# A change to a kernel

A Trainium2 kernel in raw Bass. Each change is traced through the code before it is run; then its result is given, and at the end why.

## The inputs

From the reference program:

~~~python
kernel_name = 'mk_perceiver_d2_seqx_r8_4eccc6'
~~~

The reference program's inputs, by name, type and shape:

~~~text
x: float32 [8, 32, 256]
ctx_2048: float32 [8, 512, 256]
mask_BxS2_bk0: bool [8, 512]
L0_attn_norm_w: float32 [256]
L0_attn_norm_b: float32 [256]
L0_attn_x_proj_w: float32 [256, 256]
L0_attn_dt_proj_w: float32 [256, 128]
L0_attn_dt_proj_b: float32 [256]
L0_attn_A_log: float32 [256, 64]
L0_attn_D_param: float32 [256]
L0_attn_out_proj_w: float32 [256, 256]
L0_ffn_gate_w: float32 [256, 64]
L0_ffn_bias: float32 [64]
L0_ffn_w_gate: float32 [64, 256, 96]
L0_ffn_w_up: float32 [64, 256, 96]
L0_ffn_w_down: float32 [64, 96, 256]
L0_ffn_ws_gate: float32 [256, 96]
L0_ffn_ws_up: float32 [256, 96]
L0_ffn_ws_down: float32 [96, 256]
L1_xattn_Wq: float32 [256, 256]
L1_xattn_bq: float32 [256]
L1_xattn_Wkv: float32 [256, 512]
L1_xattn_bkv: float32 [512]
L1_xattn_Wp: float32 [256, 256]
L1_xattn_bp: float32 [256]
L1_attn_W_in: float32 [1024, 256]
L1_attn_conv_w: float32 [512, 1, 4]
L1_attn_conv_b: float32 [512]
L1_attn_W_out: float32 [256, 512]
L1_attn_W_mlp1: float32 [1024, 256]
L1_attn_W_mlp2: float32 [256, 1024]
L1_ffn_gate_weight: float32 [16, 256]
L1_ffn_w_gate: float32 [16, 256, 176]
L1_ffn_w_up: float32 [16, 256, 176]
L1_ffn_w_down: float32 [16, 176, 256]
L1_ffn_ws_gate: float32 [256, 352]
L1_ffn_ws_up: float32 [256, 352]
L1_ffn_ws_down: float32 [352, 256]
~~~

## The kernel

This version passes the check below. Parts that the changes do not touch are left out, as marked.

~~~python
import concourse.bass as bass
from concourse import mybir
from contextlib import ExitStack
F32 = mybir.dt.float32
BF16 = mybir.dt.bfloat16
F16 = mybir.dt.float16
I32 = mybir.dt.int32
ALU = mybir.AluOpType
ACT = mybir.ActivationFunctionType
AX = mybir.AxisListType
ds = bass.ds
P = 128
B, L, D = 8, 32, 256
T = B * L
TC = T // P
KC = D // P
S = 512
NK = B * S
NKC = NK // P
LN_EPS = 1e-5
NEG = 1e30
ROUND = 12582912.0
N = 64
RANK = 128
# ... lines 25 to 35 left out
DC = 3
# ... lines 37 to 39 left out
RMAX = bass.bass_isa.ReduceOp.absmax
H, HD = 16, 16
INNER = 512
CONV = 4
MLP = 4 * D
class Steps:
    def __init__(self, eng, sem):
        self.eng, self.sem, self.n = eng, sem, 0
    def __call__(self, ins):
        self.n += 1
        ins.then_inc(self.sem, 1)
        self.eng.wait_ge(self.sem, self.n)
class LayerNorm:
    def __init__(self, nc, sb, sem, name):
        self.nc = nc
        self.stats = sb(name + "_stats", [P, TC, 6], F32)
        self.mv = sb(name + "_mean_var", [P, TC, 2], F32)
        self.ve = sb(name + "_var_eps", [P, TC], F32)
        self.std = sb(name + "_std", [P, TC], F32)
        self.rstd = sb(name + "_rstd", [P, TC], F32)
        self.var_ready = sem(name + "_var_ready")
        self.std_ready = sem(name + "_std_ready")
    def vector(self, dve, step, out, in_, done=None, each=None):
# ... lines 63 to 80 left out
        if each is not None:
            return
        if done is None:
            step(last)
        else:
            last.then_inc(done, 1)
    def scalar(self, act):
        act.wait_ge(self.var_ready, 1)
        self.nc.scalar.activation(self.std[:, :], self.ve[:, :], ACT.Sqrt).then_inc(self.std_ready, 1)
def transpose_tokens(nc, psum_bank, src, ident):
    out = psum_bank.rearrange("p (k t) -> p k t", k=KC)
    for t in range(TC):
        for k in range(KC):
            last = nc.tensor.transpose(out[:, k, t * P:(t + 1) * P], src[:, t, k * P:(k + 1) * P], ident[:, :])
    return last
def keep_warm(nc, g, bank, count, width=4):
    moving = g["onesb"][:, :].unsqueeze(1).to_broadcast([P, width, P])
    for _ in range(count):
        nc.tensor.matmul(bank[:, 0:width * P].rearrange("p (a b) -> p a b", a=width), g["identb"][:, :], moving,
                         start=True, stop=True)
def scope(nc):
    ctx = ExitStack()
    def sb(name, shape, dt=F32):
        return ctx.enter_context(nc.sbuf_tensor(name, shape, dt))
    def banks(name):
        return ctx.enter_context(nc.psum_tensor(name, [P, 8, 512], F32))
    def sem(name):
        return ctx.enter_context(nc.semaphore(name))
    return ctx, sb, banks, sem
def setup_stage(nc, d, g, sb, sem):
    g["x"] = sb("x_residual", [P, TC, D])
# ... lines 112 to 114 left out
    g["onesb"] = sb("ones_bf16", [P, P], BF16)
    g["before"] = sb("before_bf16", [P, P], BF16)
    g["zeros"] = sb("zeros", [P, P])
    g["w0_early"] = sb("w0_early", [P, 2, SLOT0])
# ... lines 119 to 123 left out
def xattn0_stage(nc, d, g):
    ctx, sb, banks, sem = scope(nc)
    x, ident, identb = g["x"], g["ident"], g["identb"]
    with ctx:
# ... lines 128 to 159 left out
        with nc.Block() as block:
            @block.sync
            def _(sp):
                sp.dma_start(x[:, :, :], d["x"].rearrange("(t p) c -> p t c", p=P)).then_inc(g["x_in"], 16)
                sp.dma_start(mask_i[:, :, :], d["mask"]).then_inc(mask_in, 16)
                for t in range(TC):
                    half = slice(t * NK // TC, (t + 1) * NK // TC)
                    sp.dma_start(ctxT[:, :, half], d["ctxT"][:, :, half]).then_inc(ctxT_in[t], 16)
                for t in range(TC):
                    half = slice(t * NKC // TC, (t + 1) * NKC // TC)
                    sp.dma_start(ctxk[:, half, :], d["ctx"][:, half, :]).then_inc(ctx_in[t], 16)
                sp.dma_start(g["shared0"][:, :], d["shared0"]).then_inc(g["shared_in"][0], 16)
                for s in range(2):
                    sp.dma_start(g["w0_early"][:, s, :], d["w0"][s]).then_inc(g["w0_in"][s], 16)
            @block.gpsimd
            def _(pool):
                for m in (ident, identb, g["zeros"]):
                    nc.gpsimd.memset(m[:, :], 0.0).then_inc(consts, 1)
                for m in (g["ones"], g["onesb"], g["before"]):
                    nc.gpsimd.memset(m[:, :], 1.0).then_inc(consts, 1)
                pool.wait_ge(consts, 6)
                for m in (ident, identb):
                    nc.gpsimd.affine_select(out=m[:, :], in_=m[:, :], compare_op=ALU.not_equal, fill=1.0, base=0,
                                            pattern=[[-1, P]], channel_multiplier=1).then_inc(consts, 1)
                nc.gpsimd.affine_select(out=g["before"][:, :], in_=g["before"][:, :], compare_op=ALU.is_gt, fill=0.0,
                                        base=0, pattern=[[1, P]], channel_multiplier=-1).then_inc(consts, 1)
                pool.wait_ge(consts, 9)
# ... lines 187 to 252 left out
def scan_stage(nc, d, g):
    ctx, sb, banks, sem = scope(nc)
    x, ident = g["x"], g["ident"]
    DCH = D // P
    NT = 4
    TILES = N // NT
    UN = 4
    EDGES = (0, 2 * NT, N // 2, 13 * NT, N)
    with ctx:
# ... lines 262 to 265 left out
        A = sb("b_A", [P, DCH, N])
# ... lines 267 to 325 left out
        def tiles_of(eng, body):
            for c in range(DCH):
                base = c * TILES
                with eng.Fori(0, TILES // UN - 1) as i:
                    for s in range(UN):
                        body(c, i * UN + s, i * UN + (base + s), s, True)
                for s in range(UN):
                    n = TILES - UN + s
                    body(c, n, base + n, s, s < UN - 2)
        def diagonal(eng, done, t, lo, hi):
            axes = [P, hi - lo, P]
            eng.tensor_tensor(bdiag[t][:, lo:hi, :], ident[:, :].unsqueeze(1).to_broadcast(axes),
                              bc[:, t, lo:hi].unsqueeze(2).to_broadcast(axes), ALU.mult).then_inc(done, 1)
        with nc.Block() as block:
            @block.sync
            def _(sp):
                for dst, name in ((xpT, "xprojT"), (dtwT, "dtwT"), (cols, "cols0"), (A, "A_log"), (outwT, "outwT")):
                    sp.dma_start(dst[:], d[name]).then_inc(w_in, 16)
                sp.wait_ge(cT_ready, 1)
                sp.dma_start(d["c_scratch"], cT[:, :]).then_inc(cT_stored, 16)
                sp.wait_ge(cT_stored, 16)
                src = d["c_scratch"].rearrange("(g n) t -> g (n t)", n=NT)
                for q in range(4):
                    part = slice(q * TILES // 4, (q + 1) * TILES // 4)
                    sp.dma_start(cb[:, part, :], src[part, :].partition_broadcast(P)).then_inc(cb_in, 16)
                    sp.wait_ge(cb_in, 16 * (q + 1))
            @block.gpsimd
            def _(pool):
# ... lines 354 to 362 left out
                def scale_by_c(c, n, m, s, more):
                    if c == 0 and s == 0:
                        pool.wait_ge(cb_in, n * (16 // UN) + 16)
                    pool.wait_ge(h_ready, m + (UN + 1))
                    hv = h[s][:, :].rearrange("p (t n q) -> p t n q", t=TC, n=NT)
                    cv = cb[:, ds(n, 1), :].rearrange("p o (n t q) -> p (o t) n q", t=TC, n=NT)
                    nc.gpsimd.tensor_tensor(hv, hv, cv, ALU.mult).then_inc(hc_ready, 1)
# ... lines 370 to 413 left out
                def scan(c, n, m, s, more):
                    dve.wait_ge(u_ready, m + 1)
                    dve.wait_ge(dA_ready, m * NT + NT)
                    dve.wait_ge(y_added, m + 1)
                    nc.vector.tensor_tensor_scan(h[s][:, :], dA[s % 2][:, :], ps[:, 2 * (s % 2):2 * (s % 2) + 2, :]
                                                 .rearrange("p a b -> p (a b)"), 0.0, ALU.mult, ALU.add).then_inc(h_ready, 1)
                def pair(c, n, m, s):
                    dve.wait_ge(hc_ready, m + 1)
                    hv = h[s][:, :].rearrange("p (t n q) -> p t n q", t=TC, n=NT)
                    nc.vector.tensor_tensor(hv[:, :, 0:NT // 2], hv[:, :, 0:NT // 2], hv[:, :, NT // 2:NT],
                                            ALU.add).then_inc(pair_ready, 1)
                def scan_ahead(c, n, m, s, more):
                    if more:
                        scan(c, n + 1, m + 1, (s + 1) % UN, True)
                    pair(c, n, m, s)
# ... lines 429 to 467 left out
                def decay(c, n, m, s, more):
                    act.wait_ge(h_ready, m + (UN - 1))
                    out = dA[s % 2][:, :].rearrange("p (t n b l) -> p t n b l", t=TC, n=NT, l=L)
                    src = dtT[:, c, :].rearrange("p (t b l) -> p t b l", t=TC, l=L)[:, :, :, 1:L]
                    for j in range(NT):
                        nc.scalar.activation(out[:, :, j, :, 1:L], src, ACT.Exp,
                                             scale=A[:, c, ds(n * NT + j, 1)]).then_inc(dA_ready, 1)
                tiles_of(act, decay)
            @block.tensor
            def _(pe):
# ... lines 478 to 511 left out
                def drive(c, n, m, s):
                    for t in range(TC):
                        last = nc.tensor.matmul(ps[:, 2 * (s % 2) + t, :], dtx[:, t, c * P:(c + 1) * P],
                                                bdiag[t][:, ds(n * NT, NT), :], start=True, stop=True)
                    last.then_inc(u_ready, 1)
                def sum_states(c, n, m, s, more):
                    if more:
                        pe.wait_ge(h_ready, m + (UN + 1))
                        nxt = c, n + 2
                        if isinstance(n, int) and n + 2 >= TILES:
                            nxt = c + 1, n + 2 - TILES
                        drive(*nxt, m + 2, s)
# ... lines 524 to 554 left out
class Moe:
    def __init__(self, name, groups, per, width, shared, unroll):
        self.name, self.groups, self.per, self.width = name, groups, per, width
        self.shared, self.unroll = shared, unroll
    def parts(self, w, width):
        n = KC * width
        return (w[:, 0:n].rearrange("p (k f) -> p k f", k=KC), w[:, n:2 * n].rearrange("p (k f) -> p k f", k=KC),
                w[:, 2 * n:].rearrange("p (c m) -> p c m", m=D))
MOE0 = Moe("c", NG0, EPG0, W0, F0, 4)
MOE1 = Moe("f", NG1, EPG1, W1, W1, 1)
def row_chunks(width):
    return [(c, min(P, width - c * P)) for c in range(-(-width // P))]
def route0(nc, dve, step, r, sem_logits, sem_sel, sem_count, g):
    dve.wait_ge(sem_logits, 1)
# ... lines 569 to 597 left out
def route1_logits(nc, dve, step, r, sem_max):
    dve.wait_ge(r.logits_ready, 1)
    step(nc.vector.tensor_reduce(r.nmax[:, :], r.logits_psum, AX.X, ALU.max, negate=True))
    step(nc.vector.tensor_tensor(r.scores[:, :, :], r.logits_psum,
                                 r.nmax[:, :].unsqueeze(2).to_broadcast([P, TC, E1]), ALU.add))
    nc.vector.tensor_copy(r.logit[:, :, :], r.scores[:, :, :]).then_inc(sem_max, 1)
def route1(nc, dve, step, r, sem_exp, g):
    dve.wait_ge(sem_exp, 1)
    step(nc.vector.tensor_reduce(r.sum[:, :], r.scores[:, :, :], AX.X, ALU.add))
    step(nc.vector.reciprocal(r.sum[:, :], r.sum[:, :]))
    step(nc.vector.tensor_tensor(r.ext[:, :, 0:E1], r.scores[:, :, :],
                                 r.sum[:, :].unsqueeze(2).to_broadcast([P, TC, E1]), ALU.mult))
    for t in range(TC):
        step(nc.vector.max(r.top[:, t, :], r.ext[:, t, :]))
        step(nc.vector.match_replace(r.rep[:, t, :], r.top[:, t, :], r.ext[:, t, :], -1.0))
    step(nc.vector.tensor_tensor(r.sel[:, :, :], r.rep[:, :, 0:E1], r.ext[:, :, 0:E1], ALU.not_equal))
    step(nc.vector.tensor_tensor(r.w[:, :, :], r.sel[:, :, :], r.ext[:, :, 0:E1], ALU.mult))
class Space:
    pass
def moe_stage(nc, d, g, moe):
# ... lines 618 to 622 left out
    W, UN = moe.width, moe.unroll
    rc = row_chunks(W)
    rc_shared = row_chunks(moe.shared)
    with ctx:
# ... lines 627 to 659 left out
        GU = [[ps[:, 2 * t + u, :] for u in range(2)] for t in range(TC)]
        AT = [ps[:, 4 + t, :] for t in range(TC)]
        ACC = [ps[:, 6 + t, 0:D] for t in range(TC)]
# ... lines 663 to 686 left out
        def half_steps(eng, body):
            rounds = moe.groups // UN
            with eng.Fori(0, rounds - 1) as i:
                for s in range(UN):
                    for t in range(TC):
                        body(i * UN + s, s, t, i * (2 * UN) + (2 + 2 * s + t), i, False)
            for s in range(UN):
                grp = (rounds - 1) * UN + s
                for t in range(TC):
                    body(grp, s, t, 2 + 2 * grp + t, rounds - 1, s == UN - 1)
        with nc.Block() as block:
            @block.sync
            def _(sp):
                sp.dma_start(gate_w[:, :, :], d[f"gate{nm}"]).then_inc(small_in, 16)
                if first:
                    sp.dma_start(r.bias[:, :], d["bias0"]).then_inc(small_in, 16)
                    for s in range(2, UN):
                        sp.dma_start(slots[s], d["w0"][s]).then_inc(g["w0_in"][s], 16)
                    with sp.Fori(0, moe.groups // UN - 1) as i:
                        for s in range(UN):
                            sp.wait_ge(down_done, i * (2 * UN) + (4 + 2 * s))
                            sp.dma_start(slots[s].unsqueeze(1), d["w0"][ds(i * UN + (UN + s), 1), :, :]
                                         .rearrange("o p f -> p o f")).then_inc(g["w0_in"][s], 16)
            @block.gpsimd
            def _(pool):
                nc.gpsimd.memset(r.ext[:, :, experts:], NEG).then_inc(pads_ready, 1)
                if first:
                    nc.gpsimd.memset(r.gext[:, :, G0:], NEG).then_inc(pads_ready, 1)
                    for spent in g["spent"]:
                        pool.sem_clear(spent)
# ... lines 717 to 733 left out
                def weigh(grp, s, t, q, i, end):
                    dve.wait_ge(silu_ready, q + 1)
                    nc.vector.tensor_tensor(prod[t][:, :], silu[t][:, :], GU[t][1][:, 0:W], ALU.mult).then_inc(prod_ready, 1)
                    dve.wait_ge(prod_ready, q - 1)
                    dve.wait_ge(aT_psum, q - 1)
                    wv = r.w[:, t, ds(grp * moe.per, moe.per)].unsqueeze(2).to_broadcast([P, moe.per, W // moe.per])
                    nc.vector.tensor_tensor(a[t][:, :].rearrange("p (e f) -> p e f", e=moe.per),
                                            prod[t][:, :].rearrange("p (e f) -> p e f", e=moe.per), wv,
                                            ALU.mult).then_inc(a_ready, 1)
# ... lines 743 to 747 left out
            def _(act):
# ... lines 749 to 763 left out
                def copy_aT(t, q, rows):
                    act.wait_ge(aT_psum, q + 1)
                    av = AT[t].rearrange("p (c m) -> p c m", m=P)
                    full = [c for c, k in rows if k == P]
                    if full:
                        last = nc.scalar.activation(aT[t][:, 0:len(full), :], av[:, 0:len(full), :], ACT.Copy)
                    if len(full) < len(rows):
                        c, k = rows[-1]
                        last = nc.scalar.activation(aT[t][0:k, c, :], av[0:k, c, :], ACT.Copy)
                    last.then_inc(aT_ready, 1)
                def silu_of(t, q):
                    act.wait_ge(gu_ready, q + 1)
                    nc.scalar.activation(silu[t][:, :], GU[t][0][:, 0:W], ACT.Silu).then_inc(silu_ready, 1)
# ... lines 777 to 779 left out
                def half(grp, s, t, q, i, end):
                    act.wait_ge(down_done, q - 1)
                    copy_aT(t, q, rc)
                    if not end:
                        silu_of(t, q + 2)
                half_steps(act, half)
            @block.tensor
            def _(pe):
# ... lines 788 to 797 left out
                def gate_up(t, parts, width):
                    for u in range(2):
                        for k in range(KC):
                            last = nc.tensor.matmul(GU[t][u][:, 0:width], xnT[:, k, t * P:(t + 1) * P], parts[u][:, k, :],
                                                    start=(k == 0), stop=(k == KC - 1))
                    last.then_inc(gu_ready, 1)
                def turn(t, q, rows):
                    pe.wait_ge(a_ready, q + 1)
                    for c, k in rows:
                        last = nc.tensor.transpose(AT[t][0:k, c * P:(c + 1) * P], a[t][:, c * P:c * P + k], ident[:, :])
                    last.then_inc(aT_psum, 1)
                def down(t, q, rows, parts, start, stop):
                    pe.wait_ge(aT_ready, q + 1)
                    for c, k in rows:
                        last = nc.tensor.matmul(ACC[t], aT[t][0:k, c, :], parts[2][0:k, c, :], start=(start and c == 0),
                                                stop=(stop and c == rows[-1][0]), skip_group_check=True)
                    last.then_inc(down_done, 1)
                def weights(grp, s):
                    if first:
                        return moe.parts(slots[s], W)
                    return [v.rearrange("p o k f -> p (o k) f") for v in (
                        g["w1"][:, ds(grp, 1), 0:KC * W].rearrange("p o (k f) -> p o k f", k=KC),
                        g["w1"][:, ds(grp, 1), KC * W:2 * KC * W].rearrange("p o (k f) -> p o k f", k=KC),
                        g["w1"][:, ds(grp, 1), 2 * KC * W:].rearrange("p o (k f) -> p o k f", k=DC))]
                def arrived(s, rnd):
                    if first:
                        pe.wait_ge(g["w0_in"][s], rnd * 16 + 16)
# ... lines 825 to 837 left out
                if first:
                    pe.wait_ge(sel_ready, 1)
                    for t in range(TC):
                        if t:
                            nc.tensor.matmul(r.count_psum[:, t, :], g["onesb"][:, :], r.selb[:, 0, :], start=True, stop=False)
                        last = nc.tensor.matmul(r.count_psum[:, t, :], g["before"][:, :], r.selb[:, t, :],
                                                start=(t == 0), stop=True)
                    last.then_inc(count_ready, 1)
                def half(grp, s, t, q, i, end):
                    turn(t, q, rc)
                    if not end:
                        if t == 0:
                            arrived((s + 1) % UN, i + (1 if s == UN - 1 else 0))
                        gate_up(t, weights(grp + 1, (s + 1) % UN), W)
                    down(t, q, rc, weights(grp, s), False, end)
                half_steps(pe, half)
K_PARTS = 3
KPS = 2
def layer1_memory(nc, d, g, sb, sem):
    g["v"] = sb("v", [P, NKC, D])
    g["vam"] = sb("v_absmax", [P, D])
    g["qs"] = sb("qs", [P, TC, H, 100], BF16)
    g["kT_stored"] = [sem(f"kT_stored{s}") for s in range(2)]
    g["w_inT"] = sb("w_inT", [P, KC, 2 * INNER])
    g["w_inT_in"] = sem("w_inT_in")
def layer1_experts(nc, d, g, sb, sem):
    g["w1"] = sb("w1", [P, NG1, SLOT1])
    g["shared1"] = sb("shared1", [P, SLOT1])
    g["w1_in"] = sem("w1_in")
PRODUCTS = ((0, 0), (0, 1), (0, 2), (1, 0), (1, 1), (2, 0))
QROWS = len(PRODUCTS) * HD
def quantize_queries(nc, step, src, scaled, out, rest, s, rs, absmax, qs, done):
# ... lines 870 to 877 left out
    def columns(part):
        by_row = qs[:, :, :, 0:QROWS].rearrange("p t h (e j) -> p (t h) e j", j=len(PRODUCTS))
        return [by_row[:, :, :, j] for j, (pq, _) in enumerate(PRODUCTS) if pq == part]
    def part_to(src_, part):
        for c in columns(part):
            step(nc.vector.tensor_copy(c, src_))
        return columns(part)[0]
    p0 = part_to(q3, 0)
    step(nc.vector.tensor_tensor(r3, q3, p0, ALU.subtract))
# ... lines 887 to 889 left out
def kv_stage(nc, d, g):
    ctx, sb, banks, sem = scope(nc)
    x, ident, identb = g["x"], g["ident"], g["identb"]
    STEPS = NKC // KPS
    KEYS = KPS * P
    with ctx:
# ... lines 896 to 943 left out
        CH = 5
        def all_steps(eng, body):
            for s in range(2):
                body(s, s, 0, True)
            with eng.Fori(1, STEPS // 2 - 1) as i:
                for s in range(2):
                    body(i * 2 + s, s, i, True)
            for s in range(2):
                body(STEPS - 2 + s, s, STEPS // 2 - 1, False)
        def psum_kv(s, part):
            return ps[:, 2 * s + part, :].rearrange("p (c n) -> p c n", n=D)
        psT = [ps[:, 4 + 2 * s:6 + 2 * s, :].rearrange("p a b -> p (a b)").bitcast(BF16)[:, 0:K_PARTS * KC * KEYS]
               .rearrange("p (q n) -> p q n", n=KEYS) for s in range(2)]
        with nc.Block() as block:
# ... lines 958 to 964 left out
                def load(m, s, i, more):
                    if more:
                        ahead = m * KEYS + 2 * KEYS
                        if not isinstance(m, int):
                            ahead = sp.snap(ahead)
                        sp.wait_ge(kv_psum, m + 1)
                        sp.dma_start(cT[s][:, :, :], d["ctxT"][:, :, ds(ahead, KEYS)]).then_inc(cT_in[s], 16)
                all_steps(sp, load)
            @block.vector
            def _(dve):
# ... lines 975 to 985 left out
                def copy_turned(m, s, i):
                    dve.wait_ge(kT_psum, m + 3)
                    dve.wait_ge(kT_ready, m + 2)
                    dve.wait_ge(kT_stored[s], i * 16 + 16)
                    nc.vector.tensor_copy(kT[s][:, :, :], psT[s]).then_inc(kT_ready, 1)
                def quantize_keys(m, s, i, more):
# ... lines 992 to 1005 left out
                    nc.vector.tensor_tensor(kq[s][:, :, :].rearrange("p c (h e) -> p (c h) e", e=HD), i3,
                                            sc[:, :].unsqueeze(2).to_broadcast([P, KPS * H, HD]), ALU.mult).then_inc(kq_ready, 1)
                    if isinstance(m, int) and m == STEPS - 1:
                        dve.wait_ge(part2_ready, m)
                        dve.wait_ge(part0_ready, m + 1)
# ... lines 1011 to 1028 left out
            def _(pool):
# ... lines 1030 to 1036 left out
                def split(m, s, i, more):
                    if isinstance(m, int) and m == STEPS - 1:
                        return
                    pool.wait_ge(part0_ready, m + 1)
                    nc.gpsimd.tensor_tensor(rest[s][:, :, :], kq[s][:, :, :], parts[s][:, 0], ALU.subtract).then_inc(rest_ready, 1)
                    pool.wait_ge(part1_ready, m + 1)
                    nc.gpsimd.tensor_tensor(parts[s][:, 2], rest[s][:, :, :], parts[s][:, 1], ALU.subtract).then_inc(part2_ready, 1)
                all_steps(pool, split)
            @block.scalar
            def _(act):
# ... lines 1047 to 1064 left out
                def copy_values(m, s):
                    act.wait_ge(kv_psum, m + 1)
                    nc.scalar.activation(v[:, ds(m * KPS, KPS), :], psum_kv(s, 1), ACT.Copy).then_inc(v_read, 1)
                def copy_turned(m, s, i):
                    act.wait_ge(kT_psum, m + 3)
                    act.wait_ge(kT_stored[s], i * 16 + 16)
                    nc.scalar.activation(kT[s][:, :, :], psT[s], ACT.Copy).then_inc(kT_ready, 1)
                def store(m, s):
                    act.wait_ge(kT_ready, m + 3)
                    act.dma_start(g["kT_store"][:, :, ds(m * KEYS, KEYS)], kT[s][:, :, :]).then_inc(kT_stored[s], 16)
                def split(m, s, i, more):
# ... lines 1076 to 1078 left out
                    if more or s == 0:
                        copy_values(m + 1, 1 - s)
                    before = not (isinstance(m, int) and m == 0)
                    final = isinstance(m, int) and m == STEPS - 1
                    if before and not final:
                        copy_turned(m - 1, 1 - s, i - 1 + s)
                    act.wait_ge(rest_ready, m + 3)
                    nc.scalar.activation(parts[s][:, 1], rest[s][:, :, :], ACT.Copy).then_inc(part1_ready, 1)
                    if before:
                        store(m - 1, 1 - s)
                for s in range(2):
                    act.sem_inc(kT_stored[s], 16)
                copy_values(0, 0)
                all_steps(act, split)
                store(STEPS - 1, 1)
                act.wait_ge(v_read, STEPS + 2)
            @block.tensor
            def _(pe):
                pe.sem_inc(kT_psum, 2)
                keep_warm(nc, g, ps[:, 7, :], 10)
                pe.wait_ge(xn_ready, 1)
                transpose_tokens(nc, ps[:, 4, :], xn, ident).then_inc(xnT_psum, 1)
                pe.wait_ge(xnT_ready, 1)
                pe.wait_ge(w_in, 48)
                for t in range(TC):
                    for k in range(KC):
                        last = nc.tensor.matmul(ps[:, 5, t * D:(t + 1) * D], xnT[:, k, t * P:(t + 1) * P], wq[:, k, :],
                                                start=(k == 0), stop=(k == KC - 1))
                last.then_inc(q_psum, 1)
                def project(m, s, i):
                    pe.wait_ge(cT_in[s], i * 16 + 16)
                    pe.wait_ge(k_read, m + 1)
                    pe.wait_ge(v_read, m + 1)
                    for part in range(2):
                        cols = slice(part * D, (part + 1) * D)
                        for j in range(KPS):
                            for k in range(KC):
                                nc.tensor.matmul(psum_kv(s, part)[:, j, :], cT[s][:, k, j * P:(j + 1) * P], wkv[:, k, cols],
                                                 start=(k == 0), stop=False)
                            last = nc.tensor.matmul(psum_kv(s, part)[:, j, :], g["onesb"][0:K_PARTS * 32, :],
                                                    bias_rows[:, cols], start=False, stop=True)
                    last.then_inc(kv_psum, 1)
                def turn(m, s, i, more):
                    if more:
                        project(m + 2, s, i + 1)
                    else:
                        pe.wait_ge(k_read, STEPS + 1)
                        keep_warm(nc, g, ps[:, 0, :], 12 if s == 0 else 6)
                    pe.wait_ge(part2_ready, m + 1)
                    pe.wait_ge(kT_ready, m + 1)
                    for q in range(K_PARTS):
                        for k in range(KC):
                            for j in range(KPS):
                                last = nc.tensor.transpose(psT[s][:, q * KC + k, j * P:(j + 1) * P],
                                                           parts[s][:, q, j, k * P:(k + 1) * P], identb[:, :])
                    last.then_inc(kT_psum, 1)
                pe.wait_ge(bias_ready, 3 * K_PARTS)
                for s in range(2):
                    project(s, s, 0)
                all_steps(pe, turn)
LOG255 = 5.541263545158426
HALF_ULP_ONE = 1024.0
def xattn1_stage(nc, d, g):
    ctx, sb, banks, sem = scope(nc)
    x, ident, identb = g["x"], g["ident"], g["identb"]
    QT = 4
    QUARTER = NK // QT
    CPQ = QUARTER // P
    APH = TC * QT
    HPB = 4
    LOADED = 16 * len(PRODUCTS)
    BY_DMA = (0,)
    BY_PE = tuple(j for j in range(APH) if j // QT not in BY_DMA)
    EVEN = tuple(j for j in BY_PE if j % 2 == 0)
    ODD = tuple(j for j in BY_PE if j % 2 == 1)
    RING = tuple(j for j in BY_PE if j < 2) + ("values",) + tuple(j for j in BY_PE if j >= 2)
    TURN_BANK = 6
    with ctx:
        wp = sb("d_wp", [P, KC, D])
        bp = sb("d_bp", [P, D])
        spent = g["w0_early"][:, :, :].rearrange("p s f -> p (s f)")
        qs = g["qs"]
        qT = sb("d_qT", [P, H, T], BF16)
        kst = [sb(f"d_kst{s}", [QROWS, NK], BF16) for s in range(2)]
        ident16 = sb("d_ident_f16", [P, P], F16)
        nm = sb("d_nmax", [P, TC, H, QT])
        zp = sb("d_zpart", [P, TC, H, QT])
        mb = sb("d_mm_log255", [P, TC, H, QT])
        log255 = sb("d_log255", [P, QT])
        rz = sb("d_rz", [P, TC, H])
        dm = sb("d_dm", [P, TC, H, QT])
        lift = [sb(f"d_lift{t}", [P, QT]) for t in range(TC)]
        e = [sb(f"d_e{j}", [P, QUARTER])[:, :] for j in range(4)] \
            + [spent[:, j * QUARTER:(j + 1) * QUARTER] for j in range(4)]
        r = [sb(f"d_rounded{t}", [P, NK], F16) for t in range(TC)]
        pT = [sb(f"d_probsT{s}", [P, TC, NKC, P], F16) for s in range(2)]
        unlift = sb("d_minus_1024", [P, P], F16)
        vall = sb("d_v_absmax", [P, D])
        sv = sb("d_v_scale", [P, D])
        rsv = sb("d_v_rscale", [P, D])
        vhf = [sb(f"d_vh_scaled{s}", [P, NKC, HD]) for s in range(2)]
        vh = [sb(f"d_vh{s}", [P, NKC, HD], F16) for s in range(2)]
        o = sb("d_o", [P, TC, D])
        oT = sb("d_oT", [P, KC, T])
        ps = banks("d_psum")
        flat = ps[:, :, :].rearrange("p a b -> p (a b)")
        flatb = flat.bitcast(BF16)
        chain = sem("d_dve_chain")
        w_in = sem("d_w_in")
        k_in = [sem(f"d_k_in{s}") for s in range(2)]
        ident_ready = sem("d_ident_ready")
        qT_psum = sem("d_qT_psum")
        qTa_ready = sem("d_qTa_ready")
        qTv_ready = sem("d_qTv_ready")
        scores_ready = sem("d_scores_ready")
        nm_ready = sem("d_nm_ready")
        mb_ready = sem("d_mb_ready")
        e_ready = sem("d_e_ready")
        lift_ready = sem("d_lift_ready")
        r_ready = sem("d_r_ready")
        turn_psum = sem("d_turn_psum")
        turned_in = [sem(f"d_turned_in{t}") for t in range(TC)]
        even_copied = sem("d_even_copied")
        odd_copied = sem("d_odd_copied")
        av_done = sem("d_av_done")
        vall_ready = sem("d_vall_ready")
        rsv_ready = sem("d_rsv_ready")
        vhf_ready = sem("d_vhf_ready")
        vh_ready = sem("d_vh_ready")
        o_ready = sem("d_o_ready")
        dm_ready = sem("d_dm_ready")
        de_ready = sem("d_de_ready")
        o_scaled = sem("d_o_scaled")
        oT_psum = sem("d_oT_psum")
        oT_ready = sem("d_oT_ready")
        out_psum = sem("d_out_psum")
        def rounds(body):
            for m in range(H + 2):
                body(m)
        def quarter(m, j):
            slot = (m * APH + j) % 3
            return flat[:, slot * QUARTER:(slot + 1) * QUARTER]
        def turn_bank(m, use):
            return TURN_BANK + (m * len(RING) + RING.index(use)) % 2
        def turn_tile(m, j):
            return ps[:, turn_bank(m, j), :].bitcast(F16)
        def head_cols(h):
            return slice(h * HD, (h + 1) * HD)
        def tile_of(a, j):
            t, f = j // QT, j % QT
            return a[t][:, f * QUARTER:(f + 1) * QUARTER]
        with nc.Block() as block:
            @block.sync
            def _(sp):
# ... lines 1233 to 1235 left out
                def load_keys(row, s):
                    for j, (_, pk) in enumerate(PRODUCTS):
                        sp.dma_start(kst[s][j:QROWS:len(PRODUCTS), :], parts[pk, row:row + HD, :]).then_inc(k_in[s], 16)
                for s in range(2):
                    load_keys(s * HD, s)
# ... lines 1241 to 1243 left out
                def turn_unit(m, t):
                    sp.wait_ge(r_ready, m * APH + (t + 1) * QT)
                    if m >= 2:
                        sp.wait_ge(av_done, m + 1)
                    sp.dma_start_transpose(pT[m % 2][:, t, :, :], r[t][:, :]).then_inc(turned_in[t], 16)
                for m in range(H):
                    if 0 in BY_DMA:
                        turn_unit(m, 0)
                    if m + 2 < H:
                        sp.wait_ge(scores_ready, m * APH + APH)
                        load_keys((m + 2) * HD, m % 2)
                    if 1 in BY_DMA:
                        turn_unit(m, 1)
            @block.gpsimd
            def _(pool):
# ... lines 1259 to 1261 left out
                def scale_values(m, s):
                    cols = slice(m * HD, (m + 1) * HD)
                    if m >= 2:
                        pool.wait_ge(vh_ready, m - 1)
                    nc.gpsimd.tensor_tensor(vhf[s][:, :, :], g["v"][:, :, cols],
                                            rsv[:, cols].unsqueeze(1).to_broadcast([P, NKC, HD]), ALU.mult).then_inc(vhf_ready, 1)
                def round_head(m, s):
                    scale_values(m, s)
                    for j in range(APH):
                        t, f = j // QT, j % QT
                        pool.wait_ge(lift_ready, m * TC + (t + 1))
                        pool.wait_ge(e_ready, m * APH + (j + 1))
                        if m >= 1 and j in BY_PE:
                            pool.wait_ge(turn_psum, (m - 1) * len(BY_PE) + BY_PE.index(j) + 1)
                        elif m >= 1 and f == 0:
                            pool.wait_ge(turned_in[t], m * 16)
                        nc.gpsimd.tensor_scalar(tile_of(r, j), e[j], lift[t][:, f:f + 1], HALF_ULP_ONE, ALU.mult,
                                                ALU.add).then_inc(r_ready, 1)
# ... lines 1280 to 1282 left out
            def _(dve):
# ... lines 1284 to 1292 left out
                def value_scale():
                    dve.wait_ge(vall_ready, 1)
                    step(nc.vector.tensor_scalar(sv[:, :], vall[:, :], 1.0 / 127.0, 1e-8, ALU.mult, ALU.max))
                    nc.vector.reciprocal(rsv[:, :], sv[:, :]).then_inc(rsv_ready, 1)
                def search(m, j):
                    t, f = j // QT, j % QT
                    dve.wait_ge(scores_ready, m * APH + (j + 1))
                    nc.vector.tensor_reduce(nm[:, t, m:m + 1, f:f + 1], quarter(m, j).unsqueeze(1), AX.X, ALU.max,
                                            negate=True).then_inc(nm_ready, 1)
                    if f == QT - 1:
                        dve.wait_ge(nm_ready, m * APH + (j + 1))
                        nc.vector.tensor_tensor_scan(mb[:, t, m, :], nm[:, t, m, :], log255[:, :], NEG, ALU.min,
                                                     ALU.add).then_inc(mb_ready, 1)
                def copy_even(m, j):
                    t, f = j // QT, j % QT
                    dve.wait_ge(turn_psum, m * len(BY_PE) + (BY_PE.index(j) + 1 - len(BY_PE)))
                    if 3 <= m < H + 2:
                        dve.wait_ge(av_done, m)
                    nc.vector.tensor_scalar(pT[1 - m % 2][:, t, f * CPQ:(f + 1) * CPQ, :].rearrange("p c q -> p (c q)"),
                                            turn_tile(m, j), -HALF_ULP_ONE, None, ALU.add).then_inc(even_copied, 1)
                def finish(m):
                    dve.wait_ge(av_done, m + 1)
                    nc.vector.tensor_copy(o[:, :, head_cols(m - 2)], ps[:, turn_bank(m, "values"), 0:TC * HD]
                                          .rearrange("p (t e) -> p t e", t=TC)).then_inc(o_ready, 1)
                def round_values(m):
                    s = m % 2
                    dve.wait_ge(vhf_ready, m + 1)
                    if 2 <= m < H:
                        dve.wait_ge(av_done, m + 1)
                    nc.vector.tensor_scalar(vh[s][:, :, :], vhf[s][:, :, :], ROUND, ROUND, ALU.add, ALU.subtract)\
                      .then_inc(vh_ready, 1)
                def vector_head(m):
                    for j in range(APH):
                        if m < H:
                            search(m, j)
                        if m == 0 and j == 2:
                            value_scale()
                        if j in EVEN and 1 <= m < H + 1:
                            copy_even(m, j)
                        if j == 2 and 2 <= m < H + 2:
                            finish(m)
                        if j == 5 and m < H:
                            round_values(m)
                rounds(vector_head)
# ... lines 1337 to 1342 left out
                step(nc.vector.reciprocal(rz[:, :, :], rz[:, :, :]))
                dve.wait_ge(o_ready, H)
                o4 = o[:, :, :].rearrange("p t (h e) -> p t h e", e=HD)
                step(nc.vector.tensor_tensor(o4, o4, rz[:, :, :].unsqueeze(3).to_broadcast([P, TC, H, HD]), ALU.mult))
                nc.vector.tensor_tensor(o[:, :, :], o[:, :, :], sv[:, :].unsqueeze(1).to_broadcast([P, TC, D]),
                                        ALU.mult).then_inc(o_scaled, 1)
                dve.wait_ge(w_in, 32)
                step(nc.vector.tensor_tensor(x[:, :, :], x[:, :, :], bp[:, :].unsqueeze(1).to_broadcast([P, TC, D]), ALU.add))
                dve.wait_ge(out_psum, 1)
                step(nc.vector.tensor_tensor(x[:, :, :], x[:, :, :], ps[:, 1, :].rearrange("p (t c) -> p t c", t=TC), ALU.add))
            @block.scalar
            def _(act):
                act.preload_act_table(ACT.Exp)
                for b in (0, 2):
                    act.wait_ge(qT_psum, b + 1)
                    nc.scalar.activation(qT[0:QROWS, b * HPB:(b + 1) * HPB, :],
                                         flatb[0:QROWS, b * HPB * T:(b + 1) * HPB * T]
                                         .rearrange("p (h t) -> p h t", h=HPB), ACT.Copy).then_inc(qTa_ready, 1)
                def exps(m, j):
                    t, f = j // QT, j % QT
                    act.wait_ge(nm_ready, m * APH + (j + 1))
                    if 1 <= m < H:
                        act.wait_ge(r_ready, m * APH + (j + 1 - APH))
                    nc.scalar.activation(e[j].unsqueeze(1), quarter(m, j).unsqueeze(1), ACT.Exp, bias=nm[:, t, m:m + 1, f],
                                         accum_out=zp[:, t, m:m + 1, f]).then_inc(e_ready, 1)
                    if f == QT - 1:
                        act.wait_ge(mb_ready, m * TC + (t + 1))
                        nc.scalar.activation(lift[t][:, :].unsqueeze(1), nm[:, t, m:m + 1, :], ACT.Exp, scale=-1.0,
                                             bias=mb[:, t, m:m + 1, QT - 1]).then_inc(lift_ready, 1)
                def copy_odd(m, j):
                    t, f = j // QT, j % QT
                    act.wait_ge(turn_psum, m * len(BY_PE) + (BY_PE.index(j) + 1 - len(BY_PE)))
                    if 3 <= m < H + 2:
                        act.wait_ge(av_done, m)
                    nc.scalar.activation(pT[1 - m % 2][:, t, f * CPQ:(f + 1) * CPQ, :].rearrange("p c q -> p (c q)"),
                                         turn_tile(m, j), ACT.Copy, bias=-HALF_ULP_ONE).then_inc(odd_copied, 1)
                def scalar_head(m):
                    for j in range(APH):
                        if j in ODD and 1 <= m < H + 1:
                            copy_odd(m, j)
                        if m < H:
                            exps(m, j)
                rounds(scalar_head)
                act.wait_ge(dm_ready, 1)
                nc.scalar.activation(dm[:, :, :, :], dm[:, :, :, :], ACT.Exp).then_inc(de_ready, 1)
                act.wait_ge(oT_psum, 1)
                nc.scalar.activation(oT[:, :, :], ps[:, 0, :].rearrange("p (k t) -> p k t", k=KC),
                                     ACT.Copy).then_inc(oT_ready, 1)
            @block.tensor
            def _(pe):
                for hd in range(H):
                    for t in range(TC):
                        q = hd * TC + t
                        last = nc.tensor.transpose(flatb[0:QROWS, q * P:(q + 1) * P], qs[:, t, hd, 0:QROWS], identb[:, :])
                    if hd % HPB == HPB - 1:
                        last.then_inc(qT_psum, 1)
                pe.sem_inc(av_done, 2)
                pe.wait_ge(qTa_ready, 2)
                pe.wait_ge(qTv_ready, 2)
                pe.wait_ge(ident_ready, 2)
                def scores(m, j):
                    t, f = j // QT, j % QT
                    if j == 0:
                        pe.wait_ge(k_in[m % 2], (m // 2 + 1) * LOADED)
                    if 1 <= m < H or j >= 3:
                        pe.wait_ge(e_ready, m * APH + (j - 2))
                    for b in range(QUARTER // 512):
                        at = f * QUARTER + b * 512
                        last = nc.tensor.matmul(quarter(m, j)[:, b * 512:(b + 1) * 512], qT[0:QROWS, m:m + 1, t * P:(t + 1) * P],
                                                kst[m % 2][0:QROWS, at:at + 512], start=True, stop=True)
                    last.then_inc(scores_ready, 1)
                def bank_free(m, use):
                    at, back = RING.index(use) - 2, 0
                    while at < 0:
                        at, back = at + len(RING), back + 1
                    before = RING[at]
                    if before == "values":
                        if 2 + back <= m:
                            pe.wait_ge(o_ready, m - (1 + back))
                    elif 1 + back <= m <= H + back:
                        copied, some = ((even_copied, EVEN), (odd_copied, ODD))[before % 2]
                        pe.wait_ge(copied, m * len(some) + (some.index(before) + 1 - (1 + back) * len(some)))
                def turn(m, j):
                    pe.wait_ge(r_ready, m * APH + (j + 1 - APH))
                    bank_free(m, j)
                    for b in range(CPQ):
                        last = nc.tensor.transpose(turn_tile(m, j)[:, b * P:(b + 1) * P], tile_of(r, j)[:, b * P:(b + 1) * P],
                                                   ident16[:, :])
                    last.then_inc(turn_psum, 1)
                def values(m, t):
                    out = ps[:, turn_bank(m, "values"), t * HD:(t + 1) * HD]
                    if t == 0:
                        bank_free(m, "values")
                        pe.wait_ge(vh_ready, m - 1)
                    if t in BY_DMA:
                        pe.wait_ge(turned_in[t], m * 16 - 16)
                    else:
                        pe.wait_ge(even_copied, m * len(EVEN) - len(EVEN))
                        pe.wait_ge(odd_copied, m * len(ODD) - len(ODD))
                    for b in range(NKC):
                        last = nc.tensor.matmul(out, pT[m % 2][:, t, b, :], vh[m % 2][:, b, :], start=(b == 0),
                                                stop=(b == NKC - 1 and t not in BY_DMA))
                        if t in BY_DMA:
                            last = nc.tensor.matmul(out, unlift[:, :], vh[m % 2][:, b, :], start=False, stop=(b == NKC - 1))
                    if t == TC - 1:
                        last.then_inc(av_done, 1)
                def tensor_head(m):
                    for j in range(APH):
                        if m < H:
                            scores(m, j)
                        if j == 2 and 2 <= m < H + 2:
                            values(m, 1)
                        if j in BY_PE and 1 <= m < H + 1:
                            turn(m, j)
                        if j == 1 and 2 <= m < H + 2:
                            values(m, 0)
                rounds(tensor_head)
                keep_warm(nc, g, ps[:, 2, :], 3)
                pe.wait_ge(o_scaled, 1)
                transpose_tokens(nc, ps[:, 0, :], o, ident).then_inc(oT_psum, 1)
                keep_warm(nc, g, ps[:, 2, :], 2)
                pe.wait_ge(oT_ready, 1)
                for t in range(TC):
                    for k in range(KC):
                        last = nc.tensor.matmul(ps[:, 1, t * D:(t + 1) * D], oT[:, k, t * P:(t + 1) * P], wp[:, k, :],
                                                start=(k == 0), stop=(k == KC - 1))
                last.then_inc(out_psum, 1)
def rms_norm(nc, dve, step, out, in_, ss, root_ready, count, done):
    dve.wait_ge(root_ready, count)
    step(nc.vector.tensor_scalar(ss[:, :, 1], ss[:, :, 1], 1e-12, None, ALU.max))
    step(nc.vector.reciprocal(ss[:, :, 1], ss[:, :, 1]))
    step(nc.vector.tensor_scalar(ss[:, :, 1], ss[:, :, 1], D ** 0.5, None, ALU.mult))
    nc.vector.tensor_tensor(out[:, :, :], in_[:, :, :], ss[:, :, 1:2].to_broadcast([P, TC, D]), ALU.mult).then_inc(done, 1)
def conv_stage(nc, d, g):
    ctx, sb, banks, sem = scope(nc)
    x, ident = g["x"], g["ident"]
    EC = INNER // P
    MC = MLP // P
    with ctx:
        w_in = g["w_inT"]
        w_out = sb("e_w_outT", [P, EC, D])
        mlp1 = sb("e_mlp1T", [P, KC, MLP])
        mlp2 = sb("e_mlp2T", [P, MC, D])
        conv = sb("e_conv", [P, EC, CONV + 1])
        y = sb("e_y", [P, TC, D])
        y1 = sb("e_y1", [P, TC, D])
        hn = sb("e_hn", [P, TC, D])
        sq = sb("e_sq", [P, TC, D])
        ss = sb("e_ss", [P, TC, 2])
        hT = sb("e_hT", [P, KC, T])
        h2T = sb("e_h2T", [P, KC, T])
        xc = sb("e_xc", [P, EC, T])
# ... lines 1495 to 1517 left out
        def xz(c):
            return ps[:, c // 2, (c % 2) * T:(c % 2 + 1) * T]
        with nc.Block() as block:
            @block.sync
            def _(sp):
                for dst, name in ((conv, "conv"), (w_out, "w_outT"), (mlp1, "mlp1T"), (mlp2, "mlp2T")):
                    sp.dma_start(dst[:], d[name]).then_inc(weights_in, 16)
                sp.dma_start(g["shared1"][:, :], d["shared1"]).then_inc(g["shared_in"][1], 16)
                for grp in range(NG1):
                    sp.dma_start(g["w1"][:, grp, :], d["w1"][grp]).then_inc(g["w1_in"], 16)
# ... lines 1528 to 1533 left out
                def gate(c):
                    dve.wait_ge(sx_ready, c + 1)
                    dve.wait_ge(sz_ready, EC // 2)
                    nc.vector.tensor_tensor(gy[:, c, :], sx[:, c, :], sz[:, c, :], ALU.mult).then_inc(gy_ready, 1)
# ... lines 1538 to 1566 left out
                def root(in_, count):
                    for t in range(TC):
                        act.wait_ge(y_ready, (count - 1) * TC + t + 1)
                        nc.scalar.activation(sq[:, t, :], in_[:, t, :], ACT.Square, accum_out=ss[:, t, 0:1]).then_inc(ss_ready, 1)
                    act.wait_ge(ss_ready, count * TC)
                    nc.scalar.activation(ss[:, :, 1], ss[:, :, 0], ACT.Sqrt).then_inc(root_ready, 1)
                def copy_hT(dst, count):
                    act.wait_ge(hT_psum, count)
                    nc.scalar.activation(dst[:, :, :], ps[:, 6 + count - 1, :].rearrange("p (k t) -> p k t", k=KC),
                                         ACT.Copy).then_inc(hT_ready, 1)
# ... lines 1577 to 1629 left out
def store_stage(nc, d, g):
    ctx, sb, banks, sem = scope(nc)
    with ctx:
        out_done = sem("out_done")
        with nc.Block() as block:
            @block.sync
            def _(sp):
                sp.dma_start(d["out"].rearrange("(t p) c -> p t c", p=P), g["x"][:, :, :]).then_inc(out_done, 16)
                sp.wait_ge(out_done, 16)
# ... lines 1639 to 1653 left out
def kernel(**inputs):
# ... lines 1655 to 1657 left out
    def rows(a):
        return np.ascontiguousarray(np.broadcast_to(a.reshape(1, -1), (P, a.size)))
    def chunks(a):
        return np.ascontiguousarray(a.reshape(-1, P, a.shape[-1]).transpose(1, 0, 2))
    i = {k: np.asarray(v) for k, v in inputs.items()}
    ctxt = i["ctx_2048"].reshape(NK, D)
# ... lines 1664 to 1671 left out
    def by_channel(*rows_):
        return np.ascontiguousarray(np.stack([r.reshape(KC, P) for r in rows_]).transpose(2, 0, 1))
    arrays |= {
        "xprojT": chunks(np.ascontiguousarray(i["L0_attn_x_proj_w"].T)),
# ... lines 1676 to 1680 left out
    def groups(name, experts, per, f):
        n = experts // per
        gate, up = (i[name + w].reshape(n, per, KC, P, f).transpose(0, 3, 2, 1, 4).reshape(n, P, KC * per * f)
                    for w in ("gate", "up"))
        down = i[name + "down"].reshape(n, per * f, D)
        rows_ = -(-per * f // P) * P
        down = np.concatenate([down, np.zeros((n, rows_ - per * f, D), down.dtype)], axis=1)
        down = down.reshape(n, rows_ // P, P, D).transpose(0, 2, 1, 3).reshape(n, P, -1)
        return np.ascontiguousarray(np.concatenate([gate, up, down], axis=2))
    def shared(name):
        f = i[name + "gate"].shape[1]
        one = {name + w: i[name + w][None] for w in ("gate", "up", "down")}
        i.update(one)
        return groups(name, 1, 1, f)[0]
    arrays |= {
        "w_inT": chunks(np.ascontiguousarray(i["L1_attn_W_in"].T)),
# ... lines 1697 to 1716 left out
    d = {n: nc.dram_tensor(f"in_{n}", a.shape, mybir.dt.from_np(a.dtype), kind="ExternalInput").ap()
         for n, a in arrays.items()}
    d["out"] = nc.dram_tensor("out", (T, D), F32, kind="ExternalOutput").ap()
    d["c_scratch"] = nc.dram_tensor("c_scratch", (N, T), F32).ap()
    d["kT_scratch"] = nc.dram_tensor("kT_scratch", (3, D, NK), BF16).ap()
    build(nc, d)
    r = run_bass_kernel_spmd(nc, [{f"in_{n}": a for n, a in arrays.items()}], core_ids=[0])
    return r.results[0]["out"].reshape(B, L, D)
~~~

## The check

Each version is built for the chip and then run in the instruction-level simulator with its race detector on. The run must end, and the outputs must be finite and agree with the reference within bounds. A version can fail by a data race, a semaphore race, a deadlock, NaN or inf, wrong values, a read of memory that it has not written, or a refusal by the build. The simulator fills memory that was never written with NaN and refuses most reads of bytes that still belong to an earlier tile.

## Change 1, to the kernel above

~~~diff
--- before.py
+++ after.py
@@ -1147,7 +1147,7 @@
     APH = TC * QT
     HPB = 4
     LOADED = 16 * len(PRODUCTS)
-    BY_DMA = (0,)
+    BY_DMA = ()
     BY_PE = tuple(j for j in range(APH) if j // QT not in BY_DMA)
     EVEN = tuple(j for j in BY_PE if j % 2 == 0)
     ODD = tuple(j for j in BY_PE if j % 2 == 1)
@@ -1412,16 +1412,17 @@
                                                 kst[m % 2][0:QROWS, at:at + 512], start=True, stop=True)
                     last.then_inc(scores_ready, 1)
                 def bank_free(m, use):
-                    at, back = RING.index(use) - 2, 0
-                    while at < 0:
-                        at, back = at + len(RING), back + 1
-                    before = RING[at]
-                    if before == "values":
-                        if 2 + back <= m:
-                            pe.wait_ge(o_ready, m - (1 + back))
-                    elif 1 + back <= m <= H + back:
-                        copied, some = ((even_copied, EVEN), (odd_copied, ODD))[before % 2]
-                        pe.wait_ge(copied, m * len(some) + (some.index(before) + 1 - (1 + back) * len(some)))
+                    at = m * len(RING) + RING.index(use) - 2
+                    while at >= 0:
+                        back, before = at // len(RING), RING[at % len(RING)]
+                        if before == "values" and back >= 2:
+                            pe.wait_ge(o_ready, back - 1)
+                            return
+                        if before != "values" and 1 <= back <= H:
+                            copied, some = ((even_copied, EVEN), (odd_copied, ODD))[before % 2]
+                            pe.wait_ge(copied, (back - 1) * len(some) + some.index(before) + 1)
+                            return
+                        at -= 2
                 def turn(m, j):
                     pe.wait_ge(r_ready, m * APH + (j + 1 - APH))
                     bank_free(m, j)
~~~

### Trace

**Step 1. Hunks.**
Hunk 1: `BY_DMA = (0,)` becomes `()`. It alters `BY_PE`, `EVEN`, `ODD`, `RING`, every `BY_PE.index`/`len(...)` count on `turn_psum`, `even_copied` and `odd_copied`, the bank choice in `turn_bank` (PSUM banks 6 and 7), the writers of `pT[s][:, 0]`, and the use of `turned_in` and `unlift`.
Hunk 2: `bank_free` is rewritten over a flat ring position. It touches the PE waits on `o_ready`, `even_copied` and `odd_copied`.

**Step 2. Constants.**
APH = 8, QT = 4, H = 16, QUARTER = 1024, CPQ = 8. Now `BY_PE` = 0..7, `EVEN` = (0,2,4,6), `ODD` = (1,3,5,7), and `RING` = (0, 1, "values", 2, 3, 4, 5, 6, 7), length 9. The ring index of tile 2 is 3, and that of tile 7 is 8. The bank is 6 + (9m + index) % 2, so it alternates with flat position, and position minus 2 is always the same bank.
Does PE issue in ring order? In `tensor_head`: turn 0, turn 1, `values(m, 0)` (j = 1, after the turn), `values(m, 1)` (j = 2, before the turn), turn 2, ..., turn 7. That equals `RING`.

**Step 3. Are the turn counts right?**
`turn` runs for m = 1..16 and increments `turn_psum` once, so turn(m, j) ends at 8(m-1)+j+1. The copies wait for `m * len(BY_PE) + (BY_PE.index(j) + 1 - len(BY_PE))`, the same number: m=1 j=0 gives 1; m=8 j=4 gives 61; m=16 j=7 gives 128. Pool, before it overwrites `r` for head m, waits for `(m - 1) * len(BY_PE) + BY_PE.index(j) + 1`, which is the turn that reads head m-1's tile. The former `turned_in` branch is unreachable, as every j is in `BY_PE`; a wait on a never-incremented semaphore would have hung, but both waits on `turned_in` are excluded by `t in BY_DMA` and `j in BY_PE`.

**Step 4. pT: who writes t = 0, and is it ordered?**
`copy_even` and `copy_odd` at m write `pT[1 - m % 2][:, t, f*8:(f+1)*8, :]`, now for t = 0 too; the eight tiles cover all 32 chunks of each t. `values(m, t)` takes the else branch for both t: `even_copied` >= 4(m-1), `odd_copied` >= 4(m-1). At m=2 that is 4 and 4, all copies of round 1, in `pT[0]`, which values(2) reads. At m=17 it is 64 and 64.
Overwriting: the copy at m=3 writes `pT[0]`, read by values(2). `av_done` starts at 2 and is m+1 after values(m), so the wait `av_done` >= 3 is exactly values(2). The middle round m=8 waits for 8, which is values(7). Both ordered for t = 0 as well as t = 1.

**Step 5. New bank_free by hand.**
m=1, tile 0: at = 7, back = 0, no producer; it falls through 5, 3, 1 and ends without a wait. Banks 6 and 7 held nothing in this stage: the query transposes fill 32·128 bf16 columns, 8 KiB, banks 0 to 3.
m=1, tile 3: at = 11, "values" with back 1, skipped; at = 9 is tile 0 of round 1, wait `even_copied` >= 1. That is the true previous user.
m=2, values: at = 18, tile 0, back 2: `even_copied` >= 5, round 2's first copy.
m=2, tile 3: at = 20, "values", back 2: `o_ready` >= 1; finish(2) gives the first increment.
m=8, tile 0: at = 70, index 7, tile 6, back 7: `even_copied` >= 28, round 7's last.
m=8, tile 1: at = 71, tile 7: `odd_copied` >= 28.
m=17, values: at = 153, tile 0, back 17 > 16, skipped; at = 151, index 7, tile 6, back 16: `even_copied` >= 64. Correct.
Each reuse waits for the reader, so no PE write meets a DVE or ACT read of the same bank; the Trainium skill's PSUM page makes such an overlap an error.

**Step 6. The values bank.**
values t=0 and t=1 share one bank, in 16-column halves. Does t=1's `start` destroy t=0? The t=0 group has stopped, and the skill's PSUM page says the flag clears bits, not data. No turn lies between them; scores(m, 2) uses banks 0 to 5 (three slots of two banks). `finish` reads after `av_done` >= m+1, raised on t=1's last matmul.

**Step 7. Is there a cycle?**
Steady round m. PE turn(m,0) needs r(m-1,0) and the even copy of the prior round; DVE has passed `copy_even(m-1,6)`. `copy_even(m,0)` follows search(m,0) and needs turn(m,0). values(m,0) needs that copy and all prior-round copies. turn(m,2) needs `odd_copied` of (m,1); ACT reaches it after exps(m,0), which needs search(m,0) and r(m-1,0), both earlier. DVE `copy_even(m,2)` waits for turn(m,2), then `finish(m)` for values already issued before it; turn(m,3) then gets `o_ready`. PE issues scores(m,3) between, needing e(m,0) only. `search(m,3)` on DVE stands after finish(m), which needs nothing of scores(m,3). turn(m,5) needs odd (m,3), behind exps(m,2), whose search precedes. turn(m,7) needs odd (m,5), behind exps(m,4), whose r(m-1,4) is older. turn(m,4) and turn(m,6) need even copies 2 and 4, each before a later search.
Pool r(m-1, j) needs turn(m-1, j), lift and e of round m-1 only, plus `vh_ready` m-2, raised in round m-3. No edge points forward, so the order is acyclic. In rounds 16 and 17 the scores vanish, only removing waits.

**Step 8. The removed DMA transposes on sync.**
`turn_unit` goes with its `r_ready` and `av_done` waits. `load_keys` remains behind `scores_ready` >= 8m+8, so `kst[m % 2]` is not overwritten before its readers finish. `k_in` at the next load rises only after PE passed its earlier wait.

**Step 9. Operands and values.**
The turn tile is 8·128 fp16 = 2 KiB, exactly one bank. fp16 transposes with unit step and even runs land in place. The copies subtract 1024 into fp16, so the `unlift` correction must disappear; it does, as `t in BY_DMA` is false and `stop=(b == NKC - 1 and t not in BY_DMA)` is now true at b = 31 for t=0. No memory is added; `unlift` merely goes unread. Lines 1259 to 1261 and 1284 to 1292, where `ident_ready` is presumably raised, are left out; no printed name changed there.

**Step 10. Forecast.**
No fault was found. The riskiest new access is turn(m, 3) overwriting the values bank while `finish(m)` may read it; `pe.wait_ge(o_ready, back - 1)` closes it with the exact count. The t=0 half of `pT` is closed by the else branch in `values` and by `av_done` >= m. The change should pass; the remaining doubt lies in the unseen lines.

Verdict before the run: it passes the check (chance of passing: 91 in 100).

### Result

The version passed the check. It also gave the right result on a Trainium2 chip.

## Why change 1 passed

A near version failed with a data race:

~~~text
PsumBankConflict: PSUM bank conflict (core 0): PE WRITE(d_psum) and the earlier DVE READ(d_psum) both use PSUM bank 7, partitions 0-31, and nothing orders them: the earlier instruction is DVE instruction #439 and engine PE is only synchronized with DVE instructions through #438.
[cut]
~~~

From that version to this one:

~~~diff
--- before.py
+++ after.py
@@ -1413,14 +1413,15 @@
                     last.then_inc(scores_ready, 1)
                 def bank_free(m, use):
-                    at, back = RING.index(use) - 2, 0
-                    while at < 0:
-                        at, back = at + len(RING), back + 1
-                    before = RING[at]
-                    if before == "values":
-                        if 2 + back <= m:
-                            pe.wait_ge(o_ready, m - (1 + back))
-                    elif 1 + back <= m <= H + back:
-                        copied, some = ((even_copied, EVEN), (odd_copied, ODD))[before % 2]
-                        pe.wait_ge(copied, m * len(some) + (some.index(before) + 1 - (1 + back) * len(some)))
+                    at = m * len(RING) + RING.index(use) - 2
+                    while at >= 0:
+                        back, before = at // len(RING), RING[at % len(RING)]
+                        if before == "values" and back >= 2:
+                            pe.wait_ge(o_ready, back - 1)
+                            return
+                        if before != "values" and 1 <= back <= H:
+                            copied, some = ((even_copied, EVEN), (odd_copied, ODD))[before % 2]
+                            pe.wait_ge(copied, (back - 1) * len(some) + some.index(before) + 1)
+                            return
+                        at -= 2
                 def turn(m, j):
                     pe.wait_ge(r_ready, m * APH + (j + 1 - APH))
~~~

Emptying `BY_DMA` makes `RING` nine uses long: 0, 1, "values", 2 to 7. Tiles 0 and 1 now precede the "values" use, which in round 1 does not run because `values` starts at m = 2. `turn(1, 3)` is at position 13, bank 7. Position 11 is that absent use, so the real previous user of the bank is tile 0 at position 9.

The near version looked back one use only: it met "values", `if 2 + back <= m:` was 2 <= 1, and it issued no wait. The new loop does `at -= 2` to position 9 and emits `pe.wait_ge(copied, ...)` with `even_copied` >= 1.

The message names a PE write after a DVE read on bank 7, ordered only through #438. Likely pair: `turn(1, 3)` against `copy_even(1, 0)` as #439. `scores(1, 3)` waits for `e_ready` 9, which reaches back to `search(1, 0)`, the DVE instruction just before that copy.

In the kernel before, `RING` began with "values", so the skipped use had no round-1 user before it. The rule, one bank and 32-partition quadrant not used by two engines unordered, is the message's, and the Trainium skill's PSUM page states it too.

The trace in hindsight. Step 5 decided it: "at = 11, "values" with back 1, skipped; at = 9 is tile 0 of round 1, wait `even_copied` >= 1" is the wait the near version lacked. Its other counts recompute: 5, 28, 28 and 64. Step 10 ranks the ordinary `o_ready` case as riskiest, while the near run shows the round-1 skip was the one that broke. Step 9 rested on left-out lines for `ident_ready`; the simulator pass and the chip's right result settle that doubt for this version.

To carry over. When a change reorders or lengthens a ring of shared PSUM banks, check the first and last rounds for uses that are skipped, and confirm that the wait falls back to the last use that really ran in that bank.
